# A change to a kernel

A Trainium2 kernel in Tile for eight cores. Each change is traced through the code before it is run; then its result is given, and at the end why.

## The inputs

From the reference program:

~~~python
kernel_name = 'mk_recurrent_d1_jaxref_r8_e57d2d'
~~~

The reference program's inputs, by name, type and shape, before any split over the cores:

~~~text
L0_attn_x: bfloat16 [1, 1024, 256]
L0_attn_Wq: bfloat16 [256, 256]
L0_attn_Wk: bfloat16 [256, 256]
L0_attn_Wv: bfloat16 [256, 256]
L0_attn_Wo: bfloat16 [256, 256]
L0_attn_lambda_q1: bfloat16 [16]
L0_attn_lambda_k1: bfloat16 [16]
L0_attn_lambda_q2: bfloat16 [16]
L0_attn_lambda_k2: bfloat16 [16]
L0_attn_g: bfloat16 [32]
L0_ffn_gate_w: bfloat16 [16, 256]
L0_ffn_expert_bias: bfloat16 [16]
L0_ffn_w1: bfloat16 [16, 256, 176]
L0_ffn_w2: bfloat16 [16, 176, 256]
L0_ffn_w3: bfloat16 [16, 256, 176]
L0_ffn_sw1: bfloat16 [256, 352]
L0_ffn_sw2: bfloat16 [352, 256]
L0_ffn_sw3: bfloat16 [256, 352]
~~~

## The kernel

This version passes the check below.

~~~python
import math
import concourse.bass as bass
from concourse import mybir
F32 = mybir.dt.float32
BF = mybir.dt.bfloat16
ALU = mybir.AluOpType
ACTF = mybir.ActivationFunctionType
AX = mybir.AxisListType
ET = mybir.EngineType
LAMBDA_INIT = 0.8 - 0.6 * math.exp(-0.3 * 12)
EPS = 1e-5
NEG = -1.0e30
GROUPS = [list(range(8))]
def input_shard_spec():
    return {"L0_attn_x": (None, ("core_a", "core_b", "hbm"), None)}
def kernel(tc, ins, outs):
    nc = tc.nc
    out = outs[0]
    ins = {k: v[tuple(slice(None) for _ in v.shape)] for k, v in ins.items()}
    x = ins["L0_attn_x"]
    V, A, T, G, S = nc.vector, nc.scalar, nc.tensor, nc.gpsimd, nc.sync
    with (
        tc.sbuf_pool(name="sb", bufs=1) as sb,
        tc.psum_pool(name="ps", bufs=1) as ps,
        tc.manual_schedule(engines={ET.PE, ET.Activation, ET.DVE, ET.Pool, ET.SP}),
    ):
        def tile(shape, dt, name, **kw):
            return sb.tile(shape, dt, name=name, **kw)
        def sm(name, dt=F32, n=512):
            return ps.tile([128, n], dt, tag="sm", bufs=3, name=name)
        def after(inst, dep, why):
            tc.add_manual_dep(inst.ins, dep.ins.name,
                              mybir.DependencyInfo(mybir.DependencyClass.Sync, mybir.DependencyReason.DATA),
                              reason=why)
        xo = tile([128, 256], BF, "xo")
        wq = tile([128, 2, 256], BF, "wq")
        wk = tile([128, 2, 256], BF, "wk")
        wv = tile([128, 2, 256], BF, "wv")
        gw = tile([16, 256], BF, "gw")
        biasb = tile([128, 16], BF, "biasb")
        w1 = tile([128, 16, 2, 176], BF, "w1")
        w3 = tile([128, 16, 2, 176], BF, "w3")
        sw1 = tile([128, 2, 352], BF, "sw1")
        sw3 = tile([128, 2, 352], BF, "sw3")
        w2 = tile([128, 22, 256], BF, "w2")
        sw2 = tile([128, 3, 256], BF, "sw2")
        wo = tile([128, 2, 256], BF, "wo")
        lamv = tile([128, 4, 16], BF, "lamv")
        gv = tile([128, 1], BF, "gv")
        ident = tile([128, 128], BF, "ident")
        ones = tile([128, 128], BF, "ones")
        epsc = tile([128, 1], F32, "epsc")
        expo = tile([128, 8], F32, "expo")
        warm = tile([128, 512], BF, "warm")
        srcQ = tile([128, 4, 128], BF, "srcQ")
        srcK = tile([128, 4, 128], BF, "srcK")
        srcV = tile([128, 8, 33], BF, "srcV")
        qa = tile([64, 8, 128], BF, "qa")
        ka = tile([64, 8, 128], BF, "ka")
        vA = tile([128, 8, 33], BF, "vA")
        os_ = tile([128, 8, 32], BF, "os_")
        orx = tile([128, 8, 32], BF, "orx")
        hb = tile([128, 25 * 128], BF, "hb")
        def pk(name, e=None):
            s = ins[name] if e is None else ins[name][e]
            if e is None:
                return s.rearrange("(p k) c -> p k c", k=2)
            return s.rearrange("e (p k) c -> p e k c", k=2)
        A.dma_start(out=wk[:], in_=pk("L0_attn_Wk"))
        S.dma_start(out=xo[:], in_=x[0])
        S.dma_start(out=wq[:], in_=pk("L0_attn_Wq"))
        A.dma_start(out=wv[:], in_=pk("L0_attn_Wv"))
        S.dma_start(out=gw[:], in_=ins["L0_ffn_gate_w"])
        S.dma_start(out=biasb[:], in_=ins["L0_ffn_expert_bias"].partition_broadcast(128))
        def load_pair(g):
            e = slice(2 * g, 2 * g + 2)
            return (S.dma_start(out=w1[:, e], in_=pk("L0_ffn_w1", e)),
                    S.dma_start(out=w3[:, e], in_=pk("L0_ffn_w3", e)))
        for g in range(3):
            load_pair(g)
        V.memset(warm[:], 0.0)
        V.memset(epsc[:], EPS)
        V.memset(expo[:], -0.5)
        V.memset(srcK[:], 1.0)
        V.memset(srcV[:], 1.0)
        V.memset(hb[:, 3168:3200], 0.0)
        G.memset(ident[:], 0.0)
        G.affine_select(out=ident[:], in_=ident[:], compare_op=ALU.not_equal, fill=1.0,
                        base=0, pattern=[[-1, 128]], channel_multiplier=1)
        G.memset(ones[:], 1.0)
        pw = ps.tile([128, 1024], F32, tag="sp", bufs=2, name="pw")
        for i in range(7):
            T.matmul(pw[:, 0:512], lhsT=warm[:, 0:128], rhs=warm[:], start=True, stop=True)
        with tc.collective(replica_groups=GROUPS, shared_outs=[qa[:], ka[:], vA[:]], sems=3) as cc:
            st = tile([128, 6], F32, "st")
            mv = tile([128, 2], F32, "mv")
            rstd = tile([128, 1], F32, "rstd")
            xn = tile([128, 256], BF, "xn")
            xoT = tile([128, 2, 128], BF, "xoT")
            xrT = tile([128, 2, 128], BF, "xrT")
            gT = tile([128, 2, 16], BF, "gT")
            wqp = tile([128, 2, 2, 128], BF, "wqp")
            wkp = tile([128, 2, 2, 128], BF, "wkp")
            for k in range(2):
                G.tensor_copy(wkp[:, k].rearrange("p s (h d) -> p s h d", h=8),
                              wk[:, k].rearrange("p (h s d) -> p s h d", h=8, s=2))
                A.copy(wqp[:, k].rearrange("p s (h d) -> p s h d", h=8),
                       wq[:, k].rearrange("p (h s d) -> p s h d", h=8, s=2))
            prt = sm("prt", BF, 1024)
            for k in range(2):
                T.transpose(prt[:, 128 * k : 128 * k + 128], xo[:, k::2], ident[:])
            V.bn_stats(out=st[:], in_=xo[:])
            V.bn_aggr(out=mv[:], in_=st[:])
            A.activation(rstd[:], mv[:, 1:2], ACTF.Sqrt, bias=epsc[:])
            V.reciprocal(rstd[:], rstd[:])
            V.tensor_scalar(out=xn[:], in0=xo[:], scalar1=mv[:, 0:1], scalar2=rstd[:],
                            op0=ALU.subtract, op1=ALU.mult)
            A.copy(xrT[:], prt[:, 0:256].rearrange("p (k t) -> p k t", k=2))
            pt = sm("pt", BF, 1024)
            for k in range(2):
                T.transpose(pt[:, 128 * k : 128 * k + 128], xn[:, k::2], ident[:])
            V.tensor_copy(xoT[:], pt[:, 0:256].rearrange("p (k t) -> p k t", k=2))
            pqk = ps.tile([128, 1024], F32, tag="sp", bufs=2, name="pqk")
            for i, w in ((2, wkp), (3, wkp), (0, wqp), (1, wqp)):
                o0 = 512 * (i // 2) + 128 * (i % 2)
                for k in range(2):
                    T.matmul(pqk[:, o0 : o0 + 128], lhsT=w[:, k, i % 2, :],
                             rhs=xoT[:, k, :], start=(k == 0), stop=(k == 1))
            pv = sm("pv")
            for k in range(2):
                T.matmul(pv[:, 0:256], lhsT=xoT[:, k, :], rhs=wv[:, k, :], start=(k == 0), stop=(k == 1))
            qv = srcQ[:].rearrange("p (s z) t -> p z s t", z=2)
            kv = srcK[:].rearrange("p (s z) t -> p z s t", z=2)
            kcp = V.tensor_copy(kv[:, 0], pqk[:, 512:768].rearrange("p (s t) -> p s t", s=2))
            A.copy(qv[:, 0], pqk[:, 0:256].rearrange("p (s t) -> p s t", s=2))
            for s in range(2):
                V.scalar_tensor_tensor(out=srcQ[:, 2 * s + 1, :], in0=srcK[:, 2 * s, :], scalar=-1.0,
                                       in1=pqk[:, 128 * s : 128 * s + 128], op0=ALU.mult, op1=ALU.mult)
            A.copy(srcV[:, :, 0:32], pv[:, 0:256].rearrange("p (h d) -> p h d", h=8))
            pat = "R (S a) c t -> S (c a) R t"
            ik = cc.remote_dma_broadcast_einops(ka[:], srcK[:], remote_sem=cc.sems[0], rearrange=pat)
            iq = cc.remote_dma_broadcast_einops(qa[:], srcQ[:], remote_sem=cc.sems[1], rearrange=pat)
            iv = cc.remote_dma_broadcast_einops(vA[:], srcV[:], remote_sem=cc.sems[2], rearrange="R p S f -> S p R f")
            cc.wait_inc(cc.sems[0], ik, acquire=[ka[:]])
            cc.wait_inc(cc.sems[1], iq, acquire=[qa[:]])
            cc.wait_inc(cc.sems[2], iv, acquire=[vA[:]])
        first = True
        for g in range(3, 8):
            d = load_pair(g)
            if first:
                after(d[0], kcp, "weights behind the exchange")
                first = False
        S.dma_start(out=sw1[:], in_=pk("L0_ffn_sw1"))
        S.dma_start(out=sw3[:], in_=pk("L0_ffn_sw3"))
        w2f = ins["L0_ffn_w2"].rearrange("e h d -> (e h) d").rearrange("(k p) d -> p k d", p=128)
        S.dma_start(out=w2[:, 0:8], in_=w2f[:, 0:8])
        S.dma_start(out=w2[:, 8:16], in_=w2f[:, 8:16])
        S.dma_start(out=w2[:, 16:22], in_=w2f[:, 16:22])
        S.dma_start(out=sw2[:, 0:2], in_=ins["L0_ffn_sw2"][0:256].rearrange("(k p) d -> p k d", p=128))
        S.dma_start(out=sw2[0:96, 2], in_=ins["L0_ffn_sw2"][256:352])
        S.dma_start(out=wo[:], in_=ins["L0_attn_Wo"].rearrange("(k p) c -> p k c", p=128))
        for i, n in enumerate(("q1", "k1", "q2", "k2")):
            G.dma_start(out=lamv[:, i, :], in_=ins["L0_attn_lambda_" + n].partition_broadcast(128))
        for i in range(4):
            G.dma_start(out=gv[32 * i : 32 * i + 32, :], in_=ins["L0_attn_g"].unsqueeze(1))
        pg = sm("pg", BF, 1024)
        for k in range(2):
            T.transpose(pg[:, 16 * k : 16 * k + 16], gw[:, k::2], ident[0:16, 0:16])
        V.tensor_copy(gT[:], pg[:, 0:32].rearrange("p (k e) -> p k e", k=2))
        pl = sm("pl")
        for k in range(2):
            T.matmul(pl[:, 0:16], lhsT=xrT[:, k, :], rhs=gT[:, k, :], start=(k == 0), stop=(k == 1))
        for k in range(2):
            T.matmul(pl[:, 16:32], lhsT=ones[:], rhs=gT[:, k, :], start=(k == 0), stop=(k == 1))
        gsum = tile([128, 16], F32, "gsum")
        lg = tile([128, 16], F32, "lg")
        hr = tile([128, 1], F32, "hr")
        sc = tile([128, 16], F32, "sc")
        sel = tile([128, 16], F32, "sel")
        gs = tile([128, 8], F32, "gs")
        m8 = tile([128, 8], F32, "m8")
        gm = tile([128, 4], F32, "gm")
        mk = tile([128, 16], F32, "mk")
        m8b = tile([128, 8], F32, "m8b")
        cw = tile([128, 16], F32, "cw")
        cs_ = tile([128, 1], F32, "cs_")
        V.memset(gs[:], NEG)
        V.tensor_scalar(out=hr[:], in0=rstd[:], scalar1=0.5, scalar2=None, op0=ALU.mult)
        V.tensor_scalar(out=gsum[:], in0=pl[:, 16:32], scalar1=mv[:, 0:1], scalar2=None, op0=ALU.mult)
        V.tensor_tensor(out=lg[:], in0=pl[:, 0:16], in1=gsum[:], op=ALU.subtract)
        A.activation(sc[:], lg[:], ACTF.Tanh, scale=hr[:])
        V.tensor_scalar(out=sc[:], in0=sc[:], scalar1=0.5, scalar2=0.5, op0=ALU.mult, op1=ALU.add)
        V.tensor_add(sel[:], sc[:], biasb[:])
        V.tensor_reduce(out=gs[:, 0:4], in_=sel[:].rearrange("p (g e) -> p g e", g=4), axis=AX.X, op=ALU.max)
        V.max(out=m8[:], in_=gs[:])
        V.tensor_scalar(out=gm[:], in0=gs[:, 0:4], scalar1=m8[:, 1:2], scalar2=None, op0=ALU.is_ge)
        V.tensor_scalar(out=gm[:], in0=gm[:], scalar1=-1.0, scalar2=1.0e30, op0=ALU.add, op1=ALU.mult)
        V.tensor_tensor(out=mk[:].rearrange("p (g e) -> p g e", g=4), in0=sel[:].rearrange("p (g e) -> p g e", g=4),
                        in1=gm[:].unsqueeze(2).to_broadcast([128, 4, 4]), op=ALU.add)
        V.max(out=m8b[:], in_=mk[:])
        V.scalar_tensor_tensor(out=cw[:], in0=mk[:], scalar=m8b[:, 3:4], in1=sc[:], op0=ALU.is_ge, op1=ALU.mult,
                               accum_out=cs_[:])
        V.reciprocal(cs_[:], cs_[:])
        V.tensor_scalar(out=cw[:], in0=cw[:], scalar1=cs_[:], scalar2=0.5, op0=ALU.mult, op1=ALU.mult)
        def ffn_group(g):
            pa = sm("pa")
            pb = sm("pb")
            for k in range(2):
                for pp, w, sw in ((pa, w1, sw1), (pb, w3, sw3)):
                    rhs = w[:, 2 * g : 2 * g + 2, k, :] if g < 8 else sw[:, k, :]
                    o_ = pp[:, 0:352].rearrange("p (a b) -> p a b", a=2) if g < 8 else pp[:, 0:352]
                    T.matmul(o_, lhsT=xoT[:, k, :], rhs=rhs, start=(k == 0), stop=(k == 1))
            th = tile([128, 352], BF, "th", tag="th", bufs=3)
            u = tile([128, 352], BF, "u", tag="u", bufs=3)
            A.activation(th[:], pa[:, 0:352], ACTF.Tanh, scale=0.5)
            V.scalar_tensor_tensor(out=u[:], in0=th[:], scalar=1.0, in1=pa[:, 0:352], op0=ALU.add, op1=ALU.mult)
            hs = hb[:, 352 * g : 352 * g + 352]
            if g < 8:
                for e in range(2):
                    c = slice(176 * e, 176 * e + 176)
                    V.scalar_tensor_tensor(out=hs[:, c], in0=u[:, c], scalar=cw[:, 2 * g + e : 2 * g + e + 1],
                                           in1=pb[:, c], op0=ALU.mult, op1=ALU.mult)
            else:
                V.scalar_tensor_tensor(out=hs, in0=u[:], scalar=0.5, in1=pb[:, 0:352], op0=ALU.mult, op1=ALU.mult)
        for g in range(3):
            ffn_group(g)
        lm = tile([128, 2, 16], F32, "lm")
        ls = tile([128, 2, 1], F32, "ls")
        nlam = tile([128, 1], F32, "nlam")
        gsc = tile([128, 1], F32, "gsc")
        wos = tile([128, 2, 256], BF, "wos")
        def lam_part():
            lv = lamv[:].rearrange("p (a b) d -> p a b d", b=2)
            V.tensor_mul(lm[:], lv[:, :, 0, :], lv[:, :, 1, :])
            V.tensor_reduce(out=ls[:], in_=lm[:], axis=AX.X, op=ALU.add)
            A.activation(ls[:], ls[:], ACTF.Exp)
            V.tensor_scalar(out=nlam[:], in0=ls[:, 1, :], scalar1=ls[:, 0, :], scalar2=-LAMBDA_INIT,
                            op0=ALU.subtract, op1=ALU.add)
            V.tensor_scalar(out=gsc[:], in0=gv[:], scalar1=0.5 * (1.0 - LAMBDA_INIT), scalar2=None, op0=ALU.mult)
        units = []
        for q in range(4):
            units.append((q, q))
            units += [(q, i) for i in range(q)]
        SP, P, O = {}, {}, {}
        def scores(u):
            q, i = units[u]
            sp = ps.tile([128, 2, 512], F32, tag="sp", bufs=2, name="sp")
            SP[u] = sp
            for b in range(2):
                kb = 2 * i + b
                t0, n = (2 * q, 256) if not (q == i and b == 1) else (2 * q + 1, 128)
                for s in range(2):
                    r = slice(32 * s, 32 * s + 32)
                    T.matmul(sp[:, s, 256 * b : 256 * b + n], lhsT=ka[r, kb, :],
                             rhs=qa[r, t0 : t0 + n // 128, :], start=True, stop=True, skip_group_check=True)
        def expo_(u):
            q, i = units[u]
            p = tile([128, 2, 512], BF, "P", tag="P", bufs=3)
            P[u] = p
            w = 384 if q == i else 512
            A.activation(p[:, :, 0:w], SP[u][:, :, 0:w], ACTF.Exp, scale=0.25)
            if q == i:
                d = p[:].rearrange("p s (b c) -> p s b c", b=2)[:, :, :, 0:128]
                G.affine_select(out=d, in_=d, compare_op=ALU.is_ge, fill=0.0, base=0,
                                pattern=[[0, 2], [0, 2], [1, 128]], channel_multiplier=-1)
        def pvmul(u):
            q, i = units[u]
            if i == q:
                O[q] = ps.tile([128, 2, 2, 33], F32, tag="O", bufs=1, name="O")
            first = i == q
            last_i = q - 1 if q > 0 else q
            todo = [(s, b, j) for s in range(2) for b in range(2) for j in range(2) if not (i == q and b == 1 and j == 0)]
            for n, (s, b, j) in enumerate(todo):
                c = 256 * b + 128 * (j if not (i == q and b == 1) else 0)
                T.matmul(O[q][:, j, s, :], lhsT=P[u][:, s, c : c + 128], rhs=vA[:, 2 * i + b, :],
                         start=(first and n == 0), stop=(i == last_i and n == len(todo) - 1), skip_group_check=True)
        def post(q):
            o = O[q]
            rl = tile([128, 2, 2, 1], F32, "rl", tag="rl", bufs=2)
            on = tile([128, 2, 2, 32], F32, "on", tag="on", bufs=2)
            od = tile([128, 2, 32], F32, "od", tag="od", bufs=2)
            sq = tile([128, 2, 32], F32, "sq", tag="sq", bufs=2)
            ms = tile([128, 2], F32, "ms", tag="ms", bufs=2)
            V.reciprocal(rl[:], o[:, :, :, 32:33])
            V.tensor_tensor(out=on[:].rearrange("p a b c -> p (a b) c"), in0=o[:, :, :, 0:32].rearrange("p a b c -> p (a b) c"),
                            in1=rl[:].rearrange("p a b c -> p (a b) c").to_broadcast([128, 4, 32]), op=ALU.mult)
            V.scalar_tensor_tensor(out=od[:], in0=on[:, :, 1, :], scalar=nlam[:], in1=on[:, :, 0, :], op0=ALU.mult, op1=ALU.add)
            V.tensor_mul(sq[:], od[:], od[:])
            V.tensor_reduce(out=ms[:], in_=sq[:], axis=AX.X, op=ALU.add)
            G.tensor_scalar(out=ms[:], in0=ms[:], scalar1=1.0 / 32, scalar2=EPS, op0=ALU.mult, op1=ALU.add)
            G.tensor_tensor(out=ms[:], in0=ms[:], in1=expo[:, 0:2], op=ALU.pow)
            return od, ms
        def post2(q, od, ms):
            V.tensor_tensor(out=os_[:, 2 * q : 2 * q + 2, :], in0=od[:],
                            in1=ms[:].unsqueeze(2).to_broadcast([128, 2, 32]), op=ALU.mult)
        hT = tile([128, 25, 128], BF, "hT")
        def htrans(k0, k1, eng):
            p3 = sm("pt3", BF, 1024)
            for k in range(k0, k1):
                T.transpose(p3[:, 128 * (k - k0) : 128 * (k - k0) + 128], hb[:, 128 * k : 128 * k + 128], ident[:])
            d = hT[:, k0:k1, :]
            s = p3[:, 0 : 128 * (k1 - k0)].rearrange("p (k t) -> p k t", t=128)
            (V.tensor_copy if eng is V else A.copy)(d, s)
        with tc.collective(replica_groups=GROUPS, shared_outs=[orx[:]], sems=1) as cc:
            scores(0)
            scores(1)
            sched = {2: 3, 3: 4, 4: 5, 5: 6, 6: 7, 7: 8}
            pend = None
            for u in range(10):
                q, i = units[u]
                expo_(u)
                if u == 0:
                    lam_part()
                if u in sched:
                    ffn_group(sched[u])
                if u + 2 < 10:
                    scores(u + 2)
                pvmul(u)
                if u in (0, 2, 5, 9):
                    pend = (q, *post(q))
                    if u == 9:
                        post2(*pend)
                        pend = None
                elif pend is not None:
                    post2(*pend)
                    pend = None
                if u == 6:
                    htrans(0, 8, V)
                if u == 8:
                    htrans(8, 16, V)
            (recv,) = cc.sems
            inc = cc.remote_dma_broadcast_einops(orx[:], os_[:], remote_sem=recv, rearrange="R p S f -> S p R f")
            cc.wait_inc(recv, inc, acquire=[orx[:]])
        htrans(16, 25, V) if False else None
        htrans(16, 22, A)
        htrans(22, 25, V)
        py = ps.tile([128, 512], F32, tag="sp", bufs=2, name="py")
        for k in range(25):
            if k < 22:
                T.matmul(py[:, 0:256], lhsT=hT[:, k, :], rhs=w2[:, k, :], start=(k == 0), stop=False)
            else:
                m = 128 if k < 24 else 96
                T.matmul(py[:, 0:256], lhsT=hT[0:m, k, :], rhs=sw2[0:m, k - 22, :], start=False, stop=(k == 24))
        tg = tile([128, 256], F32, "tg")
        gg = tile([128, 256], F32, "gg")
        V.tensor_scalar(out=wos[:], in0=wo[:], scalar1=gsc[:], scalar2=None, op0=ALU.mult)
        A.activation(tg[:], py[:, 0:256], ACTF.Tanh, scale=0.5)
        V.scalar_tensor_tensor(out=gg[:], in0=tg[:], scalar=1.0, in1=py[:, 0:256], op0=ALU.add, op1=ALU.mult)
        every = tile([128, 8, 256], BF, "every")
        with tc.collective(replica_groups=GROUPS, shared_outs=[every[:]], sems=1) as cc:
            po = sm("po", BF, 1024)
            of = orx[:].rearrange("p r f -> p (r f)")
            oT = tile([128, 2, 128], BF, "oT")
            for k in range(2):
                T.transpose(po[:, 128 * k : 128 * k + 128], of[:, 128 * k : 128 * k + 128], ident[:])
            V.tensor_copy(oT[:], po[:, 0:256].rearrange("p (k t) -> p k t", k=2))
            psx = ps.tile([128, 512], F32, tag="sp", bufs=2, name="psx")
            for k in range(2):
                T.matmul(psx[:, 0:256], lhsT=oT[:, k, :], rhs=wos[:, k, :], start=(k == 0), stop=(k == 1))
            fin = tile([128, 256], BF, "fin")
            sg = tile([128, 256], F32, "sg")
            V.tensor_tensor(out=sg[:], in0=psx[:, 0:256], in1=gg[:], op=ALU.mult)
            V.tensor_add(fin[:], sg[:], xo[:])
            (recv,) = cc.sems
            inc = cc.remote_dma_broadcast_einops(every[:], fin[:], remote_sem=recv, repeat="R p f -> S p R f")
            cc.wait_inc(recv, inc, acquire=[every[:]])
        orow = out[0].rearrange("(r p) d -> p r d", p=128)
        S.dma_start(out=orow, in_=every[:])
~~~

## The check

Each version is built for the chip and then run in the instruction-level simulator with its race detector on. The run must end, and the outputs must be finite and agree with the reference within bounds. A version can fail by a data race, a semaphore race, a deadlock, NaN or inf, wrong values, a read of memory that it has not written, or a refusal by the build. The simulator fills memory that was never written with NaN and refuses most reads of bytes that still belong to an earlier tile. Tile gives a tile its slot at its first write; tiles of one tag take their slots in the order in which the code first writes them, while other ready work may be reordered; a deadlock over slots is found when the kernel is built.

## Change 1, to the kernel above

~~~diff
--- before.py
+++ after.py
@@ -38,11 +38,16 @@
         wv = tile([128, 2, 256], BF, "wv")
         gw = tile([16, 256], BF, "gw")
         biasb = tile([128, 16], BF, "biasb")
-        w1 = tile([128, 16, 2, 176], BF, "w1")
-        w3 = tile([128, 16, 2, 176], BF, "w3")
-        sw1 = tile([128, 2, 352], BF, "sw1")
-        sw3 = tile([128, 2, 352], BF, "sw3")
-        w2 = tile([128, 22, 256], BF, "w2")
+        w1 = tile([128, 5648], BF, "w1")
+        w3 = tile([128, 5648], BF, "w3")
+        sw1 = tile([128, 736], BF, "sw1")
+        sw3 = tile([128, 736], BF, "sw3")
+        w2b = tile([128, 16, 256], BF, "w2b")
+        w2s = tile([128, 8, 256], BF, "w2s")
+        cwb = tile([128, 16], BF, "cwb")
+        cwT = tile([16, 128], BF, "cwT")
+        CW = tile([128, 16, 128], BF, "CW")
+        cwd = tc.dram_tile([16, 128], BF, name="cwd")
         sw2 = tile([128, 3, 256], BF, "sw2")
         wo = tile([128, 2, 256], BF, "wo")
         lamv = tile([128, 4, 16], BF, "lamv")
@@ -60,7 +65,7 @@
         vA = tile([128, 8, 33], BF, "vA")
         os_ = tile([128, 8, 32], BF, "os_")
         orx = tile([128, 8, 32], BF, "orx")
-        hb = tile([128, 25 * 128], BF, "hb")
+        hT = tile([128, 27, 128], BF, "hT")
         def pk(name, e=None):
             s = ins[name] if e is None else ins[name][e]
             if e is None:
@@ -72,18 +77,22 @@
         A.dma_start(out=wv[:], in_=pk("L0_attn_Wv"))
         S.dma_start(out=gw[:], in_=ins["L0_ffn_gate_w"])
         S.dma_start(out=biasb[:], in_=ins["L0_ffn_expert_bias"].partition_broadcast(128))
-        def load_pair(g):
-            e = slice(2 * g, 2 * g + 2)
-            return (S.dma_start(out=w1[:, e], in_=pk("L0_ffn_w1", e)),
-                    S.dma_start(out=w3[:, e], in_=pk("L0_ffn_w3", e)))
-        for g in range(3):
-            load_pair(g)
+        def load4(g):
+            e = slice(4 * g, 4 * g + 4)
+            r = []
+            for t, n in ((w1, "L0_ffn_w1"), (w3, "L0_ffn_w3")):
+                r.append(S.dma_start(out=t[:, 1408 * g : 1408 * g + 1408].rearrange("p (e k c) -> p e k c", e=4, k=2),
+                                     in_=pk(n, e)))
+            return r
+        load4(0)
         V.memset(warm[:], 0.0)
         V.memset(epsc[:], EPS)
         V.memset(expo[:], -0.5)
         V.memset(srcK[:], 1.0)
         V.memset(srcV[:], 1.0)
-        V.memset(hb[:, 3168:3200], 0.0)
+        for t, o in ((w1, 5632), (w3, 5632), (sw1, 704), (sw3, 704)):
+            V.memset(t[:, o:], 0.0)
+        V.memset(w2s[:].rearrange("p a b -> p (a b)").bitcast(F32), 0.0)
         G.memset(ident[:], 0.0)
         G.affine_select(out=ident[:], in_=ident[:], compare_op=ALU.not_equal, fill=1.0,
                         base=0, pattern=[[-1, 128]], channel_multiplier=1)
@@ -101,11 +110,11 @@
             gT = tile([128, 2, 16], BF, "gT")
             wqp = tile([128, 2, 2, 128], BF, "wqp")
             wkp = tile([128, 2, 2, 128], BF, "wkp")
+            junk = tile([128, 1], F32, "junk")
+            A.activation(junk[:], epsc[:], ACTF.Sqrt, bias=epsc[:])
             for k in range(2):
                 G.tensor_copy(wkp[:, k].rearrange("p s (h d) -> p s h d", h=8),
                               wk[:, k].rearrange("p (h s d) -> p s h d", h=8, s=2))
-                A.copy(wqp[:, k].rearrange("p s (h d) -> p s h d", h=8),
-                       wq[:, k].rearrange("p (h s d) -> p s h d", h=8, s=2))
             prt = sm("prt", BF, 1024)
             for k in range(2):
                 T.transpose(prt[:, 128 * k : 128 * k + 128], xo[:, k::2], ident[:])
@@ -113,9 +122,13 @@
             V.bn_aggr(out=mv[:], in_=st[:])
             A.activation(rstd[:], mv[:, 1:2], ACTF.Sqrt, bias=epsc[:])
             V.reciprocal(rstd[:], rstd[:])
+            for k in range(2):
+                A.copy(wqp[:, k].rearrange("p s (h d) -> p s h d", h=8),
+                       wq[:, k].rearrange("p (h s d) -> p s h d", h=8, s=2))
             V.tensor_scalar(out=xn[:], in0=xo[:], scalar1=mv[:, 0:1], scalar2=rstd[:],
                             op0=ALU.subtract, op1=ALU.mult)
             A.copy(xrT[:], prt[:, 0:256].rearrange("p (k t) -> p k t", k=2))
+            A.activation(junk[:], epsc[:], ACTF.Exp)
             pt = sm("pt", BF, 1024)
             for k in range(2):
                 T.transpose(pt[:, 128 * k : 128 * k + 128], xn[:, k::2], ident[:])
@@ -144,25 +157,8 @@
             cc.wait_inc(cc.sems[0], ik, acquire=[ka[:]])
             cc.wait_inc(cc.sems[1], iq, acquire=[qa[:]])
             cc.wait_inc(cc.sems[2], iv, acquire=[vA[:]])
-        first = True
-        for g in range(3, 8):
-            d = load_pair(g)
-            if first:
-                after(d[0], kcp, "weights behind the exchange")
-                first = False
-        S.dma_start(out=sw1[:], in_=pk("L0_ffn_sw1"))
-        S.dma_start(out=sw3[:], in_=pk("L0_ffn_sw3"))
-        w2f = ins["L0_ffn_w2"].rearrange("e h d -> (e h) d").rearrange("(k p) d -> p k d", p=128)
-        S.dma_start(out=w2[:, 0:8], in_=w2f[:, 0:8])
-        S.dma_start(out=w2[:, 8:16], in_=w2f[:, 8:16])
-        S.dma_start(out=w2[:, 16:22], in_=w2f[:, 16:22])
-        S.dma_start(out=sw2[:, 0:2], in_=ins["L0_ffn_sw2"][0:256].rearrange("(k p) d -> p k d", p=128))
-        S.dma_start(out=sw2[0:96, 2], in_=ins["L0_ffn_sw2"][256:352])
-        S.dma_start(out=wo[:], in_=ins["L0_attn_Wo"].rearrange("(k p) c -> p k c", p=128))
-        for i, n in enumerate(("q1", "k1", "q2", "k2")):
-            G.dma_start(out=lamv[:, i, :], in_=ins["L0_attn_lambda_" + n].partition_broadcast(128))
-        for i in range(4):
-            G.dma_start(out=gv[32 * i : 32 * i + 32, :], in_=ins["L0_attn_g"].unsqueeze(1))
+        after(load4(1)[0], kcp, "weights behind the exchange")
+        load4(2)
         pg = sm("pg", BF, 1024)
         for k in range(2):
             T.transpose(pg[:, 16 * k : 16 * k + 16], gw[:, k::2], ident[0:16, 0:16])
@@ -201,29 +197,75 @@
         V.scalar_tensor_tensor(out=cw[:], in0=mk[:], scalar=m8b[:, 3:4], in1=sc[:], op0=ALU.is_ge, op1=ALU.mult,
                                accum_out=cs_[:])
         V.reciprocal(cs_[:], cs_[:])
-        V.tensor_scalar(out=cw[:], in0=cw[:], scalar1=cs_[:], scalar2=0.5, op0=ALU.mult, op1=ALU.mult)
-        def ffn_group(g):
+        V.tensor_scalar(out=cwb[:], in0=cw[:], scalar1=cs_[:], scalar2=0.5, op0=ALU.mult, op1=ALU.mult)
+        PA, U = {}, {}
+        CH = {g: (4 * g, 4) for g in range(4)}
+        CH.update({4: (16, 4), 5: (20, 4), 6: (24, 3)})
+        def ffn_mm(g):
             pa = sm("pa")
             pb = sm("pb")
-            for k in range(2):
-                for pp, w, sw in ((pa, w1, sw1), (pb, w3, sw3)):
-                    rhs = w[:, 2 * g : 2 * g + 2, k, :] if g < 8 else sw[:, k, :]
-                    o_ = pp[:, 0:352].rearrange("p (a b) -> p a b", a=2) if g < 8 else pp[:, 0:352]
-                    T.matmul(o_, lhsT=xoT[:, k, :], rhs=rhs, start=(k == 0), stop=(k == 1))
-            th = tile([128, 352], BF, "th", tag="th", bufs=3)
-            u = tile([128, 352], BF, "u", tag="u", bufs=3)
-            A.activation(th[:], pa[:, 0:352], ACTF.Tanh, scale=0.5)
-            V.scalar_tensor_tensor(out=u[:], in0=th[:], scalar=1.0, in1=pa[:, 0:352], op0=ALU.add, op1=ALU.mult)
-            hs = hb[:, 352 * g : 352 * g + 352]
-            if g < 8:
-                for e in range(2):
-                    c = slice(176 * e, 176 * e + 176)
-                    V.scalar_tensor_tensor(out=hs[:, c], in0=u[:, c], scalar=cw[:, 2 * g + e : 2 * g + e + 1],
-                                           in1=pb[:, c], op0=ALU.mult, op1=ALU.mult)
+            PA[g] = (pa, pb)
+            for pp, w, sw in ((pa, w1, sw1), (pb, w3, sw3)):
+                for c in range(CH[g][1]):
+                    cs = slice(128 * c, 128 * c + 128)
+                    parts = [(0, 128)] if g not in (4, 5) else [(0, 64), (64, 64)]
+                    for n, (p0, m) in enumerate(parts):
+                        for k in range(2):
+                            if g < 4:
+                                lhsT = w[:, 352 * (4 * g + c) + 176 * k :][:, 0:128]
+                            elif g < 6:
+                                lhsT = w[:, 352 * (8 * (g - 4) + 2 * c + n) + 176 * k + 128 :][:, 0:64]
+                            else:
+                                lhsT = sw[:, 352 * k + 128 * c :][:, 0:128]
+                            T.matmul(pp[p0 : p0 + m, cs], lhsT=lhsT, rhs=xoT[:, k, :], start=(k == 0), stop=(k == 1))
+        def ffn_act(g):
+            n = 128 * CH[g][1]
+            pa, pb = PA[g]
+            th = tile([128, 512], BF, "th", tag="th", bufs=3)
+            U[g] = th
+            A.activation(th[:, 0:n], pa[:, 0:n], ACTF.Tanh, scale=0.5)
+        def ffn_dve(g):
+            c0, nc_ = CH[g]
+            n = 128 * nc_
+            pa, pb = PA[g]
+            u = tile([128, 512], BF, "u", tag="u", bufs=3)
+            V.scalar_tensor_tensor(out=u[:, 0:n], in0=U[g][:, 0:n], scalar=1.0, in1=pa[:, 0:n], op0=ALU.add, op1=ALU.mult)
+            h = hT[:, c0 : c0 + nc_, :].rearrange("p k t -> p (k t)")
+            if g < 6:
+                V.tensor_tensor(out=h, in0=u[:, 0:n], in1=pb[:, 0:n], op=ALU.mult)
             else:
-                V.scalar_tensor_tensor(out=hs, in0=u[:], scalar=0.5, in1=pb[:, 0:352], op0=ALU.mult, op1=ALU.mult)
-        for g in range(3):
-            ffn_group(g)
+                V.scalar_tensor_tensor(out=h, in0=u[:, 0:n], scalar=0.5, in1=pb[:, 0:n], op0=ALU.mult, op1=ALU.mult)
+        def ffn_gate(g):
+            c0, nc_ = CH[g]
+            if g < 4:
+                h = hT[:, c0 : c0 + 4, :]
+                G.tensor_tensor(out=h, in0=h, in1=CW[:, c0 : c0 + 4, :], op=ALU.mult)
+            else:
+                for n in range(2):
+                    r = slice(64 * n, 64 * n + 64)
+                    h = hT[r, c0 : c0 + 4, :]
+                    G.tensor_tensor(out=h, in0=h, in1=CW[r, 8 * (g - 4) + n : 8 * (g - 4) + 8 : 2, :], op=ALU.mult)
+        pct = sm("pct", BF, 1024)
+        T.transpose(pct[0:16, 0:128], cwb[:], ident[:])
+        V.tensor_copy(cwT[:], pct[0:16, 0:128])
+        S.dma_start(out=cwd[:], in_=cwT[:])
+        load4(3)
+        S.dma_start(out=CW[:].rearrange("p e t -> p (e t)"),
+                    in_=cwd[:].rearrange("e t -> (e t)").partition_broadcast(128))
+        for i, n in enumerate(("q1", "k1", "q2", "k2")):
+            S.dma_start(out=lamv[:, i, :], in_=ins["L0_attn_lambda_" + n].partition_broadcast(128))
+        for t, n in ((sw1, "L0_ffn_sw1"), (sw3, "L0_ffn_sw3")):
+            S.dma_start(out=t[:, 0:704].rearrange("p (k c) -> p k c", k=2), in_=pk(n))
+        w2i = ins["L0_ffn_w2"]
+        for e in (0, 8):
+            S.dma_start(out=w2b[:, e : e + 8], in_=w2i[e : e + 8, 0:128].rearrange("e p d -> p e d"))
+        for n in range(2):
+            S.dma_start(out=w2s[64 * n : 64 * n + 48], in_=w2i[n::2, 128:176].rearrange("e p d -> p e d"))
+        S.dma_start(out=sw2[:, 0:2], in_=ins["L0_ffn_sw2"][0:256].rearrange("(k p) d -> p k d", p=128))
+        S.dma_start(out=sw2[0:96, 2], in_=ins["L0_ffn_sw2"][256:352])
+        S.dma_start(out=wo[:], in_=ins["L0_attn_Wo"].rearrange("(k p) c -> p k c", p=128))
+        for i in range(4):
+            S.dma_start(out=gv[32 * i : 32 * i + 32, :], in_=ins["L0_attn_g"].unsqueeze(1))
         lm = tile([128, 2, 16], F32, "lm")
         ls = tile([128, 2, 1], F32, "ls")
         nlam = tile([128, 1], F32, "nlam")
@@ -236,7 +278,7 @@
             A.activation(ls[:], ls[:], ACTF.Exp)
             V.tensor_scalar(out=nlam[:], in0=ls[:, 1, :], scalar1=ls[:, 0, :], scalar2=-LAMBDA_INIT,
                             op0=ALU.subtract, op1=ALU.add)
-            V.tensor_scalar(out=gsc[:], in0=gv[:], scalar1=0.5 * (1.0 - LAMBDA_INIT), scalar2=None, op0=ALU.mult)
+            V.tensor_scalar(out=gsc[:], in0=gv[:], scalar1=0.5 * math.sqrt(32.0) * (1.0 - LAMBDA_INIT), scalar2=None, op0=ALU.mult)
         units = []
         for q in range(4):
             units.append((q, q))
@@ -287,60 +329,51 @@
             V.scalar_tensor_tensor(out=od[:], in0=on[:, :, 1, :], scalar=nlam[:], in1=on[:, :, 0, :], op0=ALU.mult, op1=ALU.add)
             V.tensor_mul(sq[:], od[:], od[:])
             V.tensor_reduce(out=ms[:], in_=sq[:], axis=AX.X, op=ALU.add)
-            G.tensor_scalar(out=ms[:], in0=ms[:], scalar1=1.0 / 32, scalar2=EPS, op0=ALU.mult, op1=ALU.add)
-            G.tensor_tensor(out=ms[:], in0=ms[:], in1=expo[:, 0:2], op=ALU.pow)
             return od, ms
         def post2(q, od, ms):
+            G.tensor_scalar(out=ms[:], in0=ms[:], scalar1=32.0 * EPS, scalar2=-0.5, op0=ALU.add, op1=ALU.pow)
             V.tensor_tensor(out=os_[:, 2 * q : 2 * q + 2, :], in0=od[:],
                             in1=ms[:].unsqueeze(2).to_broadcast([128, 2, 32]), op=ALU.mult)
-        hT = tile([128, 25, 128], BF, "hT")
-        def htrans(k0, k1, eng):
-            p3 = sm("pt3", BF, 1024)
-            for k in range(k0, k1):
-                T.transpose(p3[:, 128 * (k - k0) : 128 * (k - k0) + 128], hb[:, 128 * k : 128 * k + 128], ident[:])
-            d = hT[:, k0:k1, :]
-            s = p3[:, 0 : 128 * (k1 - k0)].rearrange("p (k t) -> p k t", t=128)
-            (V.tensor_copy if eng is V else A.copy)(d, s)
         with tc.collective(replica_groups=GROUPS, shared_outs=[orx[:]], sems=1) as cc:
+            ffn_mm(0)
             scores(0)
             scores(1)
-            sched = {2: 3, 3: 4, 4: 5, 5: 6, 6: 7, 7: 8}
+            sched = {3: 1, 4: 4, 5: 2, 6: 3, 7: 5, 8: 6}
+            gates = {5: (0,), 6: (1,), 7: (4,), 8: (2, 3)}
             pend = None
             for u in range(10):
                 q, i = units[u]
                 expo_(u)
-                if u == 0:
+                g = 0 if u == 0 else sched.get(u - 1)
+                if u == 2:
                     lam_part()
-                if u in sched:
-                    ffn_group(sched[u])
+                if pend is not None:
+                    post2(*pend)
+                    pend = None
+                if g is not None:
+                    ffn_act(g)
+                    ffn_dve(g)
                 if u + 2 < 10:
                     scores(u + 2)
+                if u in sched:
+                    ffn_mm(sched[u])
                 pvmul(u)
                 if u in (0, 2, 5, 9):
                     pend = (q, *post(q))
                     if u == 9:
                         post2(*pend)
                         pend = None
-                elif pend is not None:
-                    post2(*pend)
-                    pend = None
-                if u == 6:
-                    htrans(0, 8, V)
-                if u == 8:
-                    htrans(8, 16, V)
+                for g in gates.get(u, ()):
+                    ffn_gate(g)
             (recv,) = cc.sems
             inc = cc.remote_dma_broadcast_einops(orx[:], os_[:], remote_sem=recv, rearrange="R p S f -> S p R f")
+            ffn_gate(5)
+            py = sm("py")
+            for n, k in enumerate([0, 1, 2, 3, 4, 5, 6, 7, 16, 17, 18, 19, 8, 9, 10, 11, 12, 13, 14, 15, 24, 25, 26, 20, 21, 22, 23]):
+                m = 128 if k != 26 else 96
+                r = w2b[:, k, :] if k < 16 else (w2s[:, k - 16, :] if k < 24 else sw2[0:m, k - 24, :])
+                T.matmul(py[:, 0:256], lhsT=hT[0:m, k, :], rhs=r, start=(n == 0), stop=(n == 26))
             cc.wait_inc(recv, inc, acquire=[orx[:]])
-        htrans(16, 25, V) if False else None
-        htrans(16, 22, A)
-        htrans(22, 25, V)
-        py = ps.tile([128, 512], F32, tag="sp", bufs=2, name="py")
-        for k in range(25):
-            if k < 22:
-                T.matmul(py[:, 0:256], lhsT=hT[:, k, :], rhs=w2[:, k, :], start=(k == 0), stop=False)
-            else:
-                m = 128 if k < 24 else 96
-                T.matmul(py[:, 0:256], lhsT=hT[0:m, k, :], rhs=sw2[0:m, k - 22, :], start=False, stop=(k == 24))
         tg = tile([128, 256], F32, "tg")
         gg = tile([128, 256], F32, "gg")
         V.tensor_scalar(out=wos[:], in0=wo[:], scalar1=gsc[:], scalar2=None, op0=ALU.mult)
~~~

### Trace

1. The diff, hunk by hunk.
- Weights: `w1`/`w3` become flat [128,5648], `sw1`/`sw3` [128,736]. `w2` splits into `w2b`, `w2s`. New `cwb`, `cwT`, `CW`, and DRAM tile `cwd`.
- `hb` goes; `hT` becomes [128,27,128], allocated early.
- `load_pair` becomes `load4`; pad memsets are added, plus a zeroing of `w2s` through an F32 view.
- `junk` activations are added; the `wqp` copies move later.
- Late loads move behind routing; `load4(1)` carries the manual dependency.
- The gate scale goes to `cwb`; `ffn_group` splits into `ffn_mm`, `ffn_act`, `ffn_dve`, `ffn_gate`; `pct` (tag sm) is added.
- `gsc` gains sqrt(32); the `ms` arithmetic moves to `post2`.
- The unit loop is reordered: `lam_part` from u=0 to u=2, new `sched` and `gates`; `htrans` goes; `py` moves to tag sm.

2. Weight bounds. The `load4(g)` target is 1408 columns = 4·2·176, and g=3 ends at 5632. For g<4 the largest slice start is 352·15+176 = 5456, ending at 5584. For g=5, c=3, n=1, k=1 the start is 5280+176+128 = 5584, ending at 5648, exactly the width. Columns 5632:5648 are written by `V.memset(t[:, o:], 0.0)`. For `sw1`, k=1, c=2 gives 608..736, with 704:736 zeroed. All reads are in bounds and written.

3. Do the spilled columns harm the result? A 64-column slice holds 48 real hidden units plus 16 columns of the next block. Expert 7 with k=1 spills into expert 8, loaded by `load4(2)`, which is traced before. The surplus lands in rows 48..63 and 112..127 of chunks 16..23. `w2s` rows there stay zero, since the DMAs write only `w2s[64 * n : 64 * n + 48]`, after the memset on the same tile. Finite times zero is harmless. Chunk 26 is cut by `m = 96`.

4. Expert mapping. Chunk 16+c, half n, holds expert 2c+n; `w2i[n::2, 128:176]` puts expert 2j+n in slot j at rows 64n. For g=5, j=4+c gives 8+2c+n. The gate slice `8*(g-4)+n : 8*(g-4)+8 : 2` gives 0,2,4,6 or 1,3,5,7 for g=4, and 8,10,12,14 or 9,11,13,15 for g=5, four entries. These agree.

5. PSUM groups in `ffn_mm`. Each 128-column group runs k=0 with start then k=1 at once, so a later start clears bits only of finished groups. The Trainium skill's PSUM page says that start clears bits, not data, over the bank and the written quadrants. The 64-row outputs begin at partitions 0 and 64, both legal column positions. `pa` uses at most 512 fp32, one bank.

6. Slots of tag sm (3). Loop trips: `ffn_mm(0)` before the loop, consumed at u=0. mm(1) at u=3, consumed at u=4 before mm(4); then 2 at u=5, 3 at u=6, 5 at u=7, 6 at u=8, consumed at u=9. Each `ffn_dve` is traced before the next `ffn_mm`, so PE waits only for DVE work that needs earlier PE work. `py` follows all of these. Banks are 3+4+1 = 8. There is no cycle here.

7. Gates. `ffn_gate(0)` at u=5, 1 at 6, 4 at 7 (dve(4) at u=5), 2 and 3 at 8 (dve at 6 and 7), 5 after the loop (dve at u=8). Every gate follows its product and precedes `py`. Operands `hT` and `CW` are in SBUF at equal start partitions, so GpSimd may take them. The 0.5 sits in `cwb`; chunk group 6 keeps `scalar=0.5`.

8. `CW` path. `pct[0:16, 0:128]` is bf16 like `cwb`; the copy fills `cwT`; one SP DMA writes `cwd`, another reads it broadcast. The Trainium skill's DMA page says that two DMAs on one queue are not ordered by the queue, so a semaphore is required. `cwd` is a Tile tile, and both accesses name it, so the dependency is recorded from the tile. The definition of `dram_tile` is not printed.

9. Normalisation algebra. (sum + 32·EPS)^-0.5 equals (mean+EPS)^-0.5 / sqrt(32), and `gsc` restores sqrt(32). `post2` does the GpSimd step before the DVE product, in place on `ms`, an SBUF tile. The value is right.

10. The moved `lam_part`. Who writes `nlam` before its first read? The only writer is `V.tensor_scalar(out=nlam[:], ...)` inside `lam_part`, now called under `if u == 2:`. The reader is in `post(q)`: `V.scalar_tensor_tensor(out=od[:], in0=on[:, :, 1, :], scalar=nlam[:], ...)`.

11. The loop by hand. `units` = (0,0); (1,1),(1,0); (2,2),(2,0),(2,1); (3,3).. . At u=0: `expo_(0)`; g=0; the `lam_part` test is false; `pend` is None; act and dve for 0; `scores(2)`; `pvmul(0)`; then `if u in (0, 2, 5, 9)` is true and `post(0)` runs, reading `nlam`. At u=1: `post2(0)`. At u=2: `lam_part()` writes `nlam`, then `post(1)` reads it properly. Hence `post(0)` reads `nlam` two trips before any write.

12. Does anything close it? Dependencies come from the traced order, so a read traced first cannot wait for a later write; the later write would instead wait for that read. DVE also takes its instructions in order. No memset touches `nlam`, and it is a separate tile allocated just before. In the earlier version `lam_part` ran at u=0 ahead of `post(0)`; that was the closing line, and it has gone. `post(1)`, `post(2)` and `post(3)` are sound.

13. Remaining places. `junk` reads `epsc`, set by an earlier memset. `wqp` is still written before the q matmuls. `gsc` is written at u=2 and read only for `wos`. `gv` and `lamv` are loaded before the loop.

14. Weighing. The certain fault on every schedule is the read of unwritten `nlam` for q=0. If it were let through, it would bring NaN into `od` and then `os_[:, 0:2]`, but the unwritten read comes first. The less certain places, `cwd` and the `pow` immediate on GpSimd, show no fault in the printed lines. The forecast is failure by a read of memory never written.

Verdict before the run: it reads memory that it has not written, or goes out of bounds (chance of passing: 3 in 100).

### Result

The version was refused by the build.

~~~text
AssertionError: tensor_scalar on nc.gpsimd: op0=add and op1=pow must each be one of bypass, add, subtract, mult, max, min, is_equal, is_gt, is_ge, is_le, is_lt, the Pool engine's TENSOR_SCALAR op set (neuron-cc: NCC_IXCG966 "Instruction engine check failed (Pool)"; a bit-vector op pair is a Vector-engine-only form there, NCC_IBIR766). not_equal and the bit-vector ops run on nc.vector.tensor_scalar; divide, pow, mod and abs_max on neither engine's tensor_scalar
~~~

## Trying a fix

The message refuses a `tensor_scalar` on `nc.gpsimd` with `op0=add` and `op1=pow`: `pow` is outside the Pool op set for that form. The only such line is the one that the change put into `post2`, with `scalar1=32.0 * EPS, scalar2=-0.5`; it is first traced at u=1 for q=0. Step 14 saw no fault there. Before the change, `post` used mult and add, then a `tensor_tensor` with `op=ALU.pow` against `expo`. A repair can supply the sum plus 32·EPS in permitted ops and the power in the accepted form; `expo` is still set to -0.5. Doing this in `post2` keeps the moved arithmetic and the sqrt(32) in `gsc`. No other `tensor_scalar` uses `pow`. The refusal also hid steps 10 to 12: `nlam` needs its writer before `post(0)`, so `lam_part` returns to u=0.

~~~diff
--- before.py
+++ after.py
@@ -332,5 +332,6 @@
             return od, ms
         def post2(q, od, ms):
-            G.tensor_scalar(out=ms[:], in0=ms[:], scalar1=32.0 * EPS, scalar2=-0.5, op0=ALU.add, op1=ALU.pow)
+            G.tensor_scalar(out=ms[:], in0=ms[:], scalar1=1.0, scalar2=32.0 * EPS, op0=ALU.mult, op1=ALU.add)
+            G.tensor_tensor(out=ms[:], in0=ms[:], in1=expo[:, 0:2], op=ALU.pow)
             V.tensor_tensor(out=os_[:, 2 * q : 2 * q + 2, :], in0=od[:],
                             in1=ms[:].unsqueeze(2).to_broadcast([128, 2, 32]), op=ALU.mult)
@@ -346,5 +347,5 @@
                 expo_(u)
                 g = 0 if u == 0 else sched.get(u - 1)
-                if u == 2:
+                if u == 0:
                     lam_part()
                 if pend is not None:
~~~

Both Pool instructions now use forms that the passing kernel used, and their result is still (sum + 32·EPS)^-0.5. `nlam` is written before its first reader, and its loads are traced before the loop, so no wait cycle appears. The patch adds no tile. What remains is code that the build had not reached, mainly `ffn_gate` and the `py` products, and the unprinted dependency tracking of `cwd`. Steps 4, 6 and 7 hold, so a pass is likely. Chance of passing: 80 in 100.

The patched version passed the check.

The run confirms that the build takes both Pool instructions and that the check passes; the patched version was not run on a chip. The patch cures the refused instruction and gives up its fusion into one, as well as the later place of `lam_part`. That call could also stand after `ffn_dve(0)`, still ahead of `post(0)`. Neither hunk was run alone, so the need for the `nlam` hunk rests on the code.

## Why change 1 failed

The message itself gives the deciding rule: each op of a Pool `tensor_scalar` must be in its listed set. Before the change, `pow` stood only in a `tensor_tensor`, a different instruction, which the build accepts. For `nlam` the rule is that a read traced before the only write cannot wait for it; the call of `lam_part` at u=0 protected that read.

On a chip. The build refuses this version, so no program exists and nothing reaches a chip.

The trace in hindsight. Step 9 stopped short, and step 14 went wrong. Step 9's algebra holds. It checked the algebra of the changed `ms` line and that `ms` lies in SBUF, then closed with "The value is right." It never asked whether GpSimd's `tensor_scalar` takes `pow`. Step 14 named "the `pow` immediate on GpSimd" and dismissed it, though that line is the one refused. The printed diff gave a cue: the removed lines kept `pow` in a `tensor_tensor` against a prepared tile, `expo`, and only the new line put it in a `tensor_scalar`. The exact op set appears only in the message.

Steps 10 to 12 still follow from the code, but that fault was never reached by a run: the refusal came first, and the patched version calls `lam_part()` under `if u == 0:`. Step 14 ranked it first, although a refusal by the build comes before any simulated read.

To carry over. When a change moves an op into another instruction or to another engine, as in fusing two elementwise instructions into one, check that each op belongs to that instruction's op set on that engine. A Pool `tensor_tensor` that takes `pow` does not show that a Pool `tensor_scalar` does.
